# A change to a kernel

A Trainium2 kernel in Tile for eight cores. Each change is traced through the code before it is run; then its result is given, and at the end why.

## The inputs

From the reference program:

~~~python
kernel_name = 'mk_metaformer_d1_conv_nchw384_r4_7182b7'
~~~

The reference program's inputs, by name, type and shape, before any split over the cores:

~~~text
x: bfloat16 [32, 96, 56, 56]
L0_conv_Wf: bfloat16 [384, 96]
L0_conv_bf: bfloat16 [384]
L0_conv_Wv: bfloat16 [384, 96]
L0_conv_bv: bfloat16 [384]
L0_conv_Wp: bfloat16 [96, 384]
L0_conv_bp: bfloat16 [96]
L0_conv_sim_alpha: bfloat16 [1]
L0_conv_sim_beta: bfloat16 [1]
L0_ffn_W1: bfloat16 [384, 96]
L0_ffn_b1: bfloat16 [384]
L0_ffn_W2: bfloat16 [96, 384]
L0_ffn_b2: bfloat16 [96]
~~~

## The kernel

This version passes the check below.

~~~python
import ml_dtypes
import numpy as np
import concourse.bass as bass
import concourse.tile as tile
from concourse import mybir
from concourse.libnrt import PhysicalAddress, get_dma_mask_from_physical, logical_to_physical_core_id
BF = mybir.dt.bfloat16
F32 = mybir.dt.float32
F16 = mybir.dt.float16
I32 = mybir.dt.int32
I16 = mybir.dt.int16
AF = mybir.ActivationFunctionType
OP = mybir.AluOpType
X = mybir.AxisListType.X
NR = 8
NT = 1568
NQ = 784
TW = 112
GROUPS = list(range(8))
MAGIC = 0x5F3759DF
NTN = 8
B_AT = {6: [(0, 0.3)], 7: [(1, 0.3)], 8: [(2, 0.0), (3, 0.5)], 9: [(4, 0.0), (5, 0.5)], 10: [(6, 0.2), (7, 0.5)]}
C_AT = {8: [(0, 0.1)], 9: [(1, 0.1), (2, 0.4)], 10: [(3, 0.0), (4, 0.1), (5, 0.2)], 11: [(6, 0.0), (7, 0.5)]}
def input_shard_spec():
    return {"x": (None, None, "hbm", None)}
def _bf_table():
    cols = {}
    parts = []
    at = 0
    def put(name, arr):
        nonlocal at
        full = np.zeros((128, arr.shape[1]), np.float32)
        full[: arr.shape[0]] = arr
        cols[name] = (at, at + arr.shape[1])
        at += arr.shape[1]
        parts.append(full)
    put("ident", np.eye(128))
    pool = np.zeros((TW, 7, 16))
    for i in range(7):
        for k in range(TW):
            row, col = 4 * i + k // 28, k % 28
            pool[k, i, (row // 7) * 4 + col // 7] = 1.0
    put("pool", pool.reshape(TW, -1))
    head = np.zeros((128, 3, 8))
    for j in range(3):
        for p in range(128):
            head[p, j, (128 * j + p) // 48] = 1.0
    put("head", head.reshape(128, -1))
    sel = np.zeros((96, 255))
    sel[:, 127] = 1.0
    put("sel", sel)
    put("ones", np.ones((128, 128)))
    return np.concatenate(parts, 1).astype(ml_dtypes.bfloat16), cols
def _f32_table():
    ind1 = np.zeros((128, 76), np.float32)
    ind1[:76] = 1.0 / (76 * 96)
    ind2 = np.zeros((128, 96), np.float32)
    for o in range(95):
        for k in range(95):
            if o // 19 == k // 19:
                ind2[k, o] = 1.0 / (19 * 384)
    return np.concatenate([np.eye(128, dtype=np.float32), ind1, ind2, np.ones((128, 128), np.float32)], 1)
def _sel_table():
    t = np.zeros((8, NR, 2), np.float32)
    for p in range(8):
        for r in range(NR):
            img = 4 * r + p // 2
            g = img // 6
            lo = (4 * r) // 6
            if g < 5:
                t[p, r, g - lo] = 1.0
    return t.reshape(8, NR * 2)
def kernel(tc, ins, outs):
    nc = tc.nc
    out_d = outs[0]
    bft, bcol = _bf_table()
    cb_d = nc.inline_tensor(bft)
    cf_d = nc.inline_tensor(_f32_table())
    cs_d = nc.inline_tensor(_sel_table())
    one_d = nc.inline_tensor(np.ones((1, NT), ml_dtypes.bfloat16))
    scr = nc.dram_tensor("ln_scr", [2 * NR, 28, 56], BF, kind="Internal")
    recv = nc.dram_tensor("recv_buf", [NR, 8, 96, NT], BF, kind="Internal")
    pid_sp = nc.sync.partition_id()
    from contextlib import ExitStack
    with ExitStack() as es:
        es.enter_context(nc.allow_low_precision(reason="bf16 data"))
        es.enter_context(nc.allow_non_contiguous_dma(reason="small weights"))
        const = es.enter_context(tc.sbuf_pool(name="const", bufs=1))
        work = es.enter_context(tc.sbuf_pool(name="work", bufs=2))
        small = es.enter_context(tc.sbuf_pool(name="small", bufs=3))
        keep = es.enter_context(tc.sbuf_pool(name="keep", bufs=1))
        big = es.enter_context(tc.psum_pool(name="big", bufs=2))
        lps = es.enter_context(tc.psum_pool(name="lps", bufs=1))
        smp = es.enter_context(tc.psum_pool(name="smp", bufs=2))
        def bigt():
            return big.tile([128, 1024], F32, name="ps_big")
        def lt():
            return lps.tile([128, 1024], F32, name="ps_l")
        def trt():
            return smp.tile([128, 512], F32, name="ps_sm")[:].bitcast(BF)
        def smt():
            return smp.tile([128, 512], F32, name="ps_sm")
        cb = const.tile([128, bft.shape[1]], BF, name="cb")
        nc.sync.dma_start(out=cb[:], in_=cb_d[:, :])
        c = lambda n: cb[:, bcol[n][0]:bcol[n][1]]
        ident = c("ident")
        poolind = c("pool").rearrange("p (i m) -> p i m", m=16)
        headind = c("head").rearrange("p (j h) -> p j h", h=8)
        sel = c("sel")
        ones = c("ones")
        def load_x(r, after=None):
            xt = keep.tile([96, NT], BF, name=f"xt{r}")
            q = pid_sp // 2
            src = ins["x"][bass.ds(q + 4 * r, 1), :, :, :].rearrange("o c h w -> (o c) (h w)")
            if after is not None:
                nc.vector.tensor_copy(xt[0:1, 0:1], after[0:1, 0:1])
            nc.sync.dma_start(out=xt[:], in_=src)
            return xt
        xts = [None] * NR
        xts[0] = load_x(0)
        wf = const.tile([48, 8, 97], BF, name="wf")
        wv = const.tile([48, 8, 97], BF, name="wv")
        nc.sync.dma_start(out=wf[:, :, 0:96], in_=ins["L0_conv_Wf"][:, :].rearrange("(h p) c -> p h c", p=48))
        nc.scalar.dma_start(out=wf[:, :, 96], in_=ins["L0_conv_bf"][:].rearrange("(h p) -> p h", p=48))
        cf = const.tile([128, 128 + 76 + 96 + 128], F32, name="cf")
        nc.sync.dma_start(out=cf[:], in_=cf_d[:, :])
        identf, ind1, ind2, onesf = cf[:, 0:128], cf[:, 128:204], cf[:, 204:300], cf[:, 300:428]
        nc.sync.dma_start(out=wv[:, :, 0:96], in_=ins["L0_conv_Wv"][:, :].rearrange("(h p) c -> p h c", p=48))
        nc.scalar.dma_start(out=wv[:, :, 96], in_=ins["L0_conv_bv"][:].rearrange("(h p) -> p h", p=48))
        wp = const.tile([96, 384], BF, name="wp")
        nc.sync.dma_start(out=wp[:], in_=ins["L0_conv_Wp"][:, :])
        w1 = const.tile([76, 5, 96], BF, name="w1")
        nc.sync.dma_start(out=w1[:], in_=ins["L0_ffn_W1"][0:380, :].rearrange("(g p) c -> p g c", p=76))
        w2 = const.tile([96, 384], BF, name="w2")
        nc.sync.dma_start(out=w2[:], in_=ins["L0_ffn_W2"][:, :])
        W1T = const.tile([97, 384], BF, name="W1T")
        nc.scalar.dma_start(out=W1T[96:97, :], in_=ins["L0_ffn_b1"][:].unsqueeze(0))
        vec = const.tile([128, 4], BF, name="vec")
        nc.scalar.dma_start(out=vec[0:96, 0:1], in_=ins["L0_conv_bp"][:].unsqueeze(1))
        nc.scalar.dma_start(out=vec[0:96, 1:2], in_=ins["L0_ffn_b2"][:].unsqueeze(1))
        nc.scalar.dma_start(out=vec[:, 2:3], in_=ins["L0_conv_sim_alpha"][:].unsqueeze(0).to_broadcast([128, 1]))
        nc.scalar.dma_start(out=vec[:, 3:4], in_=ins["L0_conv_sim_beta"][:].unsqueeze(0).to_broadcast([128, 1]))
        selt = const.tile([128, NR * 2], F32, name="selt")
        nc.sync.dma_start(out=selt[:], in_=cs_d[bass.ds(pid_sp, 1), :].to_broadcast([128, NR * 2]))
        bp = const.tile([96, 1], F32, name="bp")
        nc.vector.tensor_copy(bp[:], vec[0:96, 0:1])
        b2 = const.tile([96, 1], F32, name="b2")
        nc.vector.tensor_copy(b2[:], vec[0:96, 1:2])
        alpha = const.tile([128, 1], F32, name="alpha")
        nc.vector.tensor_copy(alpha[:], vec[:, 2:3])
        hbeta = const.tile([128, 1], F32, name="hbeta")
        nc.vector.tensor_scalar(hbeta[:], vec[:, 3:4], 0.5, None, op0=OP.mult)
        NB = 2
        xnq = [const.tile([97, NT + 16], BF, name=f"xnq{i}") for i in range(NB)]
        xnT = [const.tile([112, 14 * 98 + 32], BF, name=f"xnT{i}") for i in range(NB)]
        sqb = [const.tile([128, 3, NT + 16], BF, name=f"sqb{i}") for i in range(1)]
        tnb = [const.tile([97, NT], BF, name=f"tnb{i}") for i in range(NTN)]
        bdb = [const.tile([97, 1032], BF, name=f"bdb{i}") for i in range(2)]
        pmb = [const.tile([128, 128], BF, name=f"pmb{i}") for i in range(2)]
        nc.gpsimd.memset(sqb[0][:, :, NT:], 0.0)
        for i in range(NB):
            nc.vector.memset(xnq[i][:, NT:], 0.0)
            nc.sync.dma_start(out=xnq[i][96:97, 0:NT], in_=one_d[:, :])
            nc.gpsimd.memset(xnT[i][:, 13 * 98:], 0.0)
            nc.gpsimd.memset(xnT[i][:, :].rearrange("p (a b) -> p a b", b=2)[:, 48:686:49, 1], 0.0)
        for i in range(2):
            nc.gpsimd.memset(bdb[i][:], 0.0)
            nc.gpsimd.memset(pmb[i][:, 96:], 0.0)
        for i in range(NTN):
            nc.sync.dma_start(out=tnb[i][96:97, :], in_=one_d[:, :])
        WfT = const.tile([97, 384], BF, name="WfT")
        Qm = const.tile([97, 8, 128], BF, name="Qm")
        MT = const.tile([97, 8, 97], BF, name="MT")
        W2T = const.tile([128, 3, 96], BF, name="W2T")
        def center(w, np_, ng, name):
            s = small.tile([np_, ng], F32, name=f"cs_{name}")
            nc.vector.tensor_reduce(s[:], w, axis=X, op=OP.add)
            nc.vector.tensor_scalar(s[:], s[:], -1.0 / 96, None, op0=OP.mult)
            nc.vector.tensor_tensor(w, w, s[:].unsqueeze(2).to_broadcast([np_, ng, 96]), op=OP.add)
        def prep_f():
            center(wf[:, :, 0:96], 48, 8, "wf")
            tr = trt()
            for h in range(8):
                nc.tensor.transpose(tr[0:97, h * 48:h * 48 + 48], wf[:, h, :], ident[0:48, 0:48])
            nc.scalar.copy(WfT[:], tr[0:97, 0:384])
            ps = bigt()
            for h in range(8):
                nc.tensor.matmul(ps[0:97, h * 128:h * 128 + 97], wf[:, h, :], wf[:, h, :], start=True, stop=True)
            nc.vector.memset(Qm[:, :, 97:], 0.0)
            nc.scalar.copy(Qm[:, :, 0:97], ps[0:97, :].rearrange("p (h c) -> p h c", h=8)[:, :, 0:97])
        def prep_v():
            center(wv[:, :, 0:96], 48, 8, "wv")
            tr = trt()
            for h in range(8):
                nc.tensor.transpose(tr[0:48, h * 96:h * 96 + 96], wp[:, h * 48:h * 48 + 48], ident[0:96, 0:96])
            wpT = const.tile([48, 8, 96], BF, name="wpT")
            nc.scalar.copy(wpT[:].rearrange("p h o -> p (h o)"), tr[0:48, 0:768])
            ps = bigt()
            for h in range(8):
                nc.tensor.matmul(ps[0:97, h * 128:h * 128 + 96], wv[:, h, :], wpT[:, h, :], start=True, stop=True)
            nc.gpsimd.memset(MT[:, :, 96:97], 0.0)
            nc.gpsimd.memset(MT[96:97, :, 96:97], 1.0)
            nc.scalar.copy(MT[:, :, 0:96], ps[0:97, :].rearrange("p (h c) -> p h c", h=8)[:, :, 0:96])
        def prep_ffn():
            rs1 = small.tile([76, 5], F32, name="rs1")
            nc.vector.tensor_reduce(rs1[:], w1[:], axis=X, op=OP.add)
            ps = smt()
            nc.tensor.matmul(ps[0:76, 0:5], ind1[0:76, :], rs1[:], start=True, stop=True)
            mn1 = small.tile([76, 5], F32, name="mn1")
            nc.vector.tensor_copy(mn1[:], ps[0:76, 0:5])
            z1 = work.tile([76, 5, 96], F32, name="z1", bufs=1)
            nc.vector.tensor_tensor(z1[:], w1[:], mn1[:].unsqueeze(2).to_broadcast([76, 5, 96]), op=OP.subtract)
            s1 = const.tile([76, 5, 96], BF, name="s1w")
            nc.scalar.activation(s1[:], z1[:], AF.Sign)
            center(s1[:], 76, 5, "w1")
            tr = trt()
            for g in range(5):
                nc.tensor.transpose(tr[0:96, g * 76:g * 76 + 76], s1[:, g, :], ident[0:76, 0:76])
            nc.scalar.copy(W1T[0:96, 0:380], tr[0:96, 0:380])
            nc.vector.memset(W1T[0:96, 380:384], 0.0)
            rs2 = small.tile([96, 1], F32, name="rs2")
            nc.vector.tensor_reduce(rs2[:], w2[:], axis=X, op=OP.add)
            ps = smt()
            nc.tensor.matmul(ps[0:96, 0:1], ind2[0:96, :], rs2[:], start=True, stop=True)
            mn2 = small.tile([96, 1], F32, name="mn2")
            nc.vector.tensor_scalar(mn2[:], ps[0:96, 0:1], -1.0, None, op0=OP.mult)
            s2 = const.tile([96, 384], BF, name="s2w")
            nc.scalar.activation(s2[:], w2[:], AF.Sign, bias=mn2[:])
            tr = trt()
            for j in range(3):
                nc.tensor.transpose(tr[:, j * 96:j * 96 + 96], s2[:, j * 128:j * 128 + 128], ident[0:96, 0:96])
            nc.scalar.copy(W2T[:].rearrange("p j o -> p (j o)"), tr[:, 0:288])
            nc.vector.memset(W2T[:, :, 95:96], 0.0)
        def rsqrt(v, shape, name, out=None):
            n = shape
            y = small.tile(n, F32, name=f"rq_y{name}")
            a = small.tile(n, F32, name=f"rq_a{name}")
            full = tuple(slice(None) for _ in n)
            vi, yi = v.bitcast(I32), y[full].bitcast(I32)
            nc.vector.tensor_scalar(yi, vi, 1, None, op0=OP.logical_shift_right)
            nc.vector.tensor_scalar(yi, yi, -1.0, float(MAGIC), op0=OP.mult, op1=OP.add)
            for it in range(2):
                nc.vector.tensor_tensor(a[full], y[full], y[full], op=OP.mult)
                nc.vector.scalar_tensor_tensor(a[full], a[full], -0.5, v, op0=OP.mult, op1=OP.mult)
                dst = y[full] if (it == 0 or out is None) else out
                nc.vector.scalar_tensor_tensor(dst, a[full], 1.5, y[full], op0=OP.add, op1=OP.mult)
            return y
        def ln_stats(srcs, slots, eps, eng, nm):
            n = 28 * len(srcs)
            sqs = []
            for src in srcs:
                sq = work.tile([96, NT], BF, name="lnsq")
                if eng is None:
                    nc.vector.tensor_tensor(sq[:, 0:1120], src[:, 0:1120], src[:, 0:1120], op=OP.mult)
                    nc.gpsimd.tensor_tensor(sq[:, 1120:], src[:, 1120:], src[:, 1120:], op=OP.mult)
                elif eng is nc.scalar:
                    nc.scalar.activation(sq[:], src, AF.Square)
                else:
                    eng.tensor_tensor(sq[:], src, src, op=OP.mult)
                sqs.append(sq[:])
            st = smt()
            for c0, group in ((56, sqs), (0, srcs)):
                for k, src in enumerate(group):
                    for j in range(28):
                        R = 28 * k + j
                        nc.tensor.matmul(st[:, c0:c0 + 56], sel[0:96, 127 - R:255 - R], src[:, j * 56:j * 56 + 56],
                                         start=R == 0, stop=R == n - 1)
            m2 = small.tile([n, 56], F32, name="m2")
            nc.scalar.activation(m2[:], st[0:n, 0:56], AF.Square, scale=1.0 / 96)
            v = small.tile([n, 56], F32, name="var")
            nc.vector.scalar_tensor_tensor(v[:], st[0:n, 56:112], 1.0 / 96, m2[:], op0=OP.mult, op1=OP.subtract)
            nc.vector.tensor_scalar(v[:], v[:], 0.0, eps, op0=OP.max, op1=OP.add)
            rb = small.tile([n, 56], BF, name="rbf")
            rsqrt(v[:], [n, 56], "ln", out=rb[:])
            for k, slot in enumerate(slots):
                nc.sync.dma_start(out=scr[slot, :, :], in_=rb[28 * k:28 * k + 28, :])
        def ln_load(slot, nm):
            bc = work.tile([96, NT], BF, name="lnbc" + nm, bufs=3 if nm == "a" else 2)
            nc.sync.dma_start(out=bc[:], in_=scr[slot, :, :].rearrange("a b -> (a b)").unsqueeze(0).to_broadcast([96, NT]))
            return bc
        def mm784(ps, M, lhsT, rhs, **kw):
            nc.tensor.matmul(ps[0:M, 0:512], lhsT, rhs[:, 0:512], **kw)
            nc.tensor.matmul(ps[0:M, 512:784], lhsT, rhs[:, 512:784], **kw)
        def local_max(pm, np_, name):
            m = small.tile([np_, 1], F32, name=f"lm_{name}")
            nc.vector.tensor_reduce(m[:], pm, axis=X, op=OP.max)
            ps = smt()
            nc.tensor.transpose(ps[0:1, 0:np_], m[:], identf[0:np_, 0:np_])
            o = keep.tile([1, 1], F32, name=f"lmo_{name}")
            nc.vector.tensor_reduce(o[:], ps[0:1, 0:np_], axis=X, op=OP.max)
            return o
        e1 = [keep.tile([1, 8, 1], F32, name=f"e1_{r}") for r in range(NR)]
        e2 = [keep.tile([1, 8, 1], F32, name=f"e2_{r}") for r in range(NR)]
        SG1 = keep.tile([128, 5], F32, name="SG1")
        SG2 = keep.tile([128, 5], F32, name="SG2")
        tts, y2s, hs = [None] * NR, [None] * NR, [None] * NR
        bc1, bc2, a1out, rns = [None] * NR, [None] * NR, [None] * NR, [None] * NR
        def stage_a0(rs, eng=nc.gpsimd):
            ln_stats([xts[r][:] for r in rs], [2 * r for r in rs], 1e-6, eng, "a")
        def stage_a1(r):
            xt = xts[r]
            bc = bc1[r]
            xq = xnq[r % NB]
            v = lambda a: a.rearrange("c (a q b) -> c q a b", q=2, b=28)
            for q in range(2):
                nc.vector.tensor_tensor(xq[0:96, q * NQ:(q + 1) * NQ].rearrange("c (a b) -> c a b", b=28),
                                        v(xt[:])[:, q], v(bc[:])[:, q], op=OP.mult)
            yield
            xT = xnT[r % NB]
            tr = bigt()[:].bitcast(BF)
            for i in range(14):
                o = (i // 7) * 1024 + (i % 7) * 98
                nc.tensor.transpose(tr[:, o:o + 97], xq[0:97, i * TW:i * TW + 128], ident[0:97, 0:97])
            nc.scalar.copy(xT[:, 0:14 * 98].rearrange("p (q i c) -> p q i c", q=2, c=98)[:, :, :, 0:97],
                           tr[0:112, :].rearrange("p (q f) -> p q f", q=2)[:, :, 0:686]
                           .rearrange("p q (i c) -> p q i c", c=98)[:, :, :, 0:97])
            yield
            ps = smt()
            for q in range(2):
                for i in range(7):
                    k = (7 * q + i) * 98
                    nc.tensor.matmul(ps[:, q * 16:q * 16 + 16], xT[:, k:k + 128], poolind[0:112, i, :],
                                     start=i == 0, stop=i == 6)
            xp = small.tile([97, 32], BF, name="xp")
            nc.scalar.activation(xp[:], ps[0:97, 0:32], AF.Copy, scale=1.0 / 49)
            yield
            ps = smt()
            for h in range(8):
                nc.tensor.matmul(ps[:, h * 32:h * 32 + 32], Qm[:, h, :], xp[:], start=True, stop=True)
            gs = small.tile([97, 8, 32], F32, name="gs")
            nc.scalar.copy(gs[:].rearrange("p h m -> p (h m)"), ps[0:97, 0:256])
            yield
            prod = small.tile([97, 32, 8], BF, name="prod")
            nc.vector.tensor_tensor(prod[:].rearrange("p m h -> p h m"), gs[:],
                                    xp[:].unsqueeze(1).to_broadcast([97, 8, 32]), op=OP.mult)
            ps = smt()
            for q in range(2):
                nc.tensor.matmul(ps[:, q:q + 1], prod[:, q * 16:q * 16 + 16, :].rearrange("p m h -> p (m h)"),
                                 ones[0:97, 0:1], start=True, stop=True)
            yield
            ssq = small.tile([128, 2], F32, name="ssq")
            nc.vector.tensor_scalar(ssq[:], ps[:, 0:2], 1e-24, None, op0=OP.max)
            rs = rsqrt(ssq[:], [128, 2], "g")
            yield
            D = small.tile([128, 2, 128], F32, name="D")
            for q in range(2):
                nc.vector.tensor_scalar(D[:, q, :], identf, rs[:, q:q + 1], alpha[:], op0=OP.mult, op1=OP.mult)
            ps = smt()
            nc.tensor.matmul(ps[:, 0:256], onesf, D[:].rearrange("p q k -> p (q k)"), start=True, stop=True)
            gt = small.tile([97, 32, 8], mybir.dt.float16, name="gt")
            nc.vector.tensor_tensor(gt[:], gs[:].rearrange("p h m -> p m h"),
                                    ps[0:97, 0:256].rearrange("p (m h) -> p m h", h=8), op=OP.mult)
            a1out[r] = (xp, gt)
            yield
        def stage_a1d(r):
            sq = sqb[0]
            xq = xnq[r % NB]
            for j in range(3):
                for s in range(2):
                    ps = bigt()
                    mm784(ps, 128, WfT[:, j * 128:(j + 1) * 128], xq[0:97, s * NQ:(s + 1) * NQ], start=True, stop=True)
                    nc.scalar.activation(sq[:, j, s * NQ:(s + 1) * NQ], ps[:, 0:784], AF.Square)
                    yield
            ps = smt()
            for i in range(14):
                for j in range(3):
                    nc.tensor.matmul(ps[:, i * 8:i * 8 + 8], sq[:, j, i * TW:i * TW + 128], headind[:, j, :],
                                     start=j == 0, stop=j == 2)
            nv = small.tile([112, 112], F32, name="nv")
            nc.vector.tensor_scalar(nv[:], ps[0:112, 0:112], 1e-24, None, op0=OP.max)
            rn = rsqrt(nv[:], [112, 112], "n")
            rns[r] = rn[:]
            yield
        def stage_a2(r):
            xp, gt = a1out[r]
            rn = rns[r]
            xq, xT, xt = xnq[r % NB], xnT[r % NB], xts[r]
            tt = tts[r] = xt
            mx = small.tile([112, 14, 8], F32, name="mx")
            mks = []
            for q in range(2):
                L = lt()
                for i in range(7):
                    k = (7 * q + i) * TW
                    nc.tensor.matmul(L[:, i * 128:i * 128 + 128], xq[0:97, k:k + 128],
                                     gt[:, q * 16:q * 16 + 16, :].rearrange("p m h -> p (m h)"), start=True, stop=True)
                Lv = L[0:112, 0:896].rearrange("p (i m h) -> p i m h", m=16, h=8)
                mq = mx[:, 7 * q:7 * q + 7, :]
                nc.vector.tensor_reduce(mq, Lv.rearrange("p i m h -> p i h m"), axis=X, op=OP.max)
                mk = work.tile([112, 7, 16, 8], BF, name="mk")
                nc.vector.tensor_tensor(mk[:], Lv, mq.unsqueeze(2).to_broadcast([112, 7, 16, 8]), op=OP.is_equal)
                mks.append(mk)
                yield
            co = small.tile([112, 112], F32, name="co")
            nc.vector.tensor_tensor(co[:], mx[:].rearrange("p i h -> p (i h)"), rn, op=OP.mult)
            th = small.tile([112, 112], F32, name="th")
            nc.scalar.activation(th[:], co[:], AF.Tanh, scale=0.5, bias=hbeta[0:112, :])
            sim = small.tile([112, 14, 8], BF, name="sim")
            nc.vector.tensor_scalar(sim[:].rearrange("p i h -> p (i h)"), th[:], 0.5, 0.5, op0=OP.mult, op1=OP.add)
            Ss = []
            for q in range(2):
                S = work.tile([112, 7, 16, 8], BF, name="S")
                nc.vector.tensor_tensor(
                    S[:], mks[q][:], sim[:, 7 * q:7 * q + 7, :].unsqueeze(2).to_broadcast([112, 7, 16, 8]), op=OP.mult)
                Ss.append(S[:].rearrange("p i m h -> p i (m h)"))
            yield
            v = lambda a: a.rearrange("c (a q b) -> c q a b", q=2, b=28)
            STs = []
            for q in range(2):
                Sf = Ss[q]
                ps = smt()
                for i in range(7):
                    k = (7 * q + i) * 98
                    nc.tensor.matmul(ps[:, 0:128], xT[:, k:k + 128], Sf[:, i, :], start=i == 0, stop=i == 6)
                bdv = bdb[q][:].rearrange("p (h k) -> p h k", k=129)[:, :, 0:128].rearrange("p h (m e) -> p h m e", e=8)[:, :, :, 0]
                nc.vector.tensor_tensor(bdv, ps[0:97, 0:128].rearrange("p (m h) -> p h m", h=8),
                                        xp[:, q * 16:q * 16 + 16].unsqueeze(1).to_broadcast([97, 8, 16]), op=OP.add)
                tr = lt()[:].bitcast(BF)
                for i in range(7):
                    nc.tensor.transpose(tr[:, i * TW:i * TW + TW], Sf[:, i, :], ident[0:112, 0:112])
                ST = work.tile([128, NQ], BF, name="ST")
                nc.scalar.copy(ST[:], tr[:, 0:NQ])
                STs.append(ST)
                yield
            for q in range(2):
                ST, bd = STs[q], bdb[q]
                ps = smt()
                for h in range(8):
                    nc.tensor.matmul(ps[:, 0:97], bd[:, h * 128:h * 128 + 128], MT[:, h, :], start=h == 0, stop=h == 7)
                ri = small.tile([128, 1], F32, name="ri")
                nc.vector.reciprocal(ri[:], ps[:, 96:97])
                pm = pmb[q]
                nc.scalar.activation(pm[:, 0:96], ps[:, 0:96], AF.Copy, scale=ri[:])
                ps = lt()
                xv = v(xt[:])[:, q]
                nc.tensor.matmul(ps[0:96, 0:512], pm[:, 0:96], ST[:, 0:512], start=True, stop=False)
                nc.tensor.matmul(ps[0:96, 0:504], ident[0:96, 0:96], xv[:, 0:18], start=False, stop=False)
                nc.tensor.matmul(ps[0:96, 504:512], ident[0:96, 0:96], xv[:, 18, 0:8], start=False, stop=True)
                nc.tensor.matmul(ps[0:96, 512:784], pm[:, 0:96], ST[:, 512:784], start=True, stop=False)
                nc.tensor.matmul(ps[0:96, 512:532], ident[0:96, 0:96], xv[:, 18, 8:28], start=False, stop=False)
                nc.tensor.matmul(ps[0:96, 532:784], ident[0:96, 0:96], xv[:, 19:28], start=False, stop=True)
                nc.scalar.activation(xv, ps[0:96, 0:784].rearrange("c (a b) -> c a b", b=28), AF.Identity, bias=bp[:])
                yield
        def stage_l2(r):
            ln_stats([tts[r][:]], [2 * r + 1], 1e-5, None, "b")
            bc2[r] = ln_load(2 * r + 1, "b")
        def stage_a3(r, cc):
            tt = tts[r]
            bc = bc2[r]
            tn = tnb[r % NTN]
            nc.gpsimd.tensor_tensor(tn[0:96, :], tt[:], bc[:], op=OP.mult)
            yield
            pm = small.tile([128, 6], F32, name="pm1")
            for s in range(2):
                for j in range(3):
                    ps = bigt()
                    mm784(ps, 128, W1T[:, j * 128:(j + 1) * 128], tn[:, s * NQ:(s + 1) * NQ], start=True, stop=True)
                    nc.vector.tensor_reduce(pm[:, 2 * j + s:2 * j + s + 1], ps[:, 0:784], axis=X, op=OP.max,
                                            apply_absolute_value=True)
                    yield
            o = local_max(pm[:], 128, f"a{r}")
            inc = cc.remote_dma_broadcast_einops(e1[r][:], o[:], remote_sem=cc.sems[r], repeat="R p f -> S p R f")
            cc.wait_inc(cc.sems[r], inc, acquire=[e1[r][:]])
            yield
        def group_scale(g, e, SG, name):
            pieces = []
            lo, hi = 12 * g, 12 * g + 12
            for r in range(NR):
                a, b = max(lo, 8 * r), min(hi, 8 * r + 8)
                if a < b:
                    pieces.append((r, a - 8 * r, b - 8 * r))
            t = small.tile([1, 4], F32, name=f"gm_{name}")
            for k, (r, a, b) in enumerate(pieces):
                nc.vector.tensor_reduce(t[:, k:k + 1], e[r][:, a:b, 0], axis=X, op=OP.max)
            gm = small.tile([1, 4], F32, name=f"gs_{name}")
            nc.vector.tensor_reduce(gm[:, 0:1], t[:, 0:len(pieces)], axis=X, op=OP.max)
            nc.vector.tensor_scalar(gm[:, 1:2], gm[:, 0:1], 1e-5, None, op0=OP.add)
            nc.vector.tensor_scalar(gm[:, 2:3], gm[:, 0:1], 1e-30, None, op0=OP.max)
            rc = small.tile([1, 2], F32, name=f"gr_{name}")
            nc.vector.reciprocal(rc[:], gm[:, 1:3])
            nc.vector.tensor_scalar(rc[:, 1:2], rc[:, 1:2], 128.0 - 1e-5, None, op0=OP.mult)
            sc = small.tile([1, 1], F32, name=f"gc_{name}")
            nc.vector.scalar_tensor_tensor(sc[:], rc[:, 0:1], 128.0, rc[:, 1:2], op0=OP.mult, op1=OP.min)
            ps = smt()
            nc.tensor.matmul(ps[:, 0:1], onesf[0:1, :], sc[:], start=True, stop=True)
            nc.vector.tensor_copy(SG[:, g:g + 1], ps[:, 0:1])
        def round_scale(r, SG, name):
            lo, hi = (4 * r) // 6, (4 * r + 3) // 6
            if lo == hi:
                return SG[:, lo:lo + 1]
            t = small.tile([128, 1], F32, name=f"rsc_{name}")
            nc.vector.tensor_scalar(t[:], SG[:, lo:lo + 1], selt[:, 2 * r:2 * r + 1], None, op0=OP.mult)
            if hi < 5:
                nc.vector.scalar_tensor_tensor(t[:], SG[:, hi:hi + 1], selt[:, 2 * r + 1:2 * r + 2], t[:],
                                               op0=OP.mult, op1=OP.add)
            return t[:]
        def stage_b(r, cc):
            s1 = round_scale(r, SG1, "b")
            tn = tnb[r % NTN]
            y2 = keep.tile([96, NT], BF, name=f"y2_{r}")
            y2s[r] = y2
            pm = small.tile([96, 2], F32, name="pm2")
            for s in range(2):
                hq = work.tile([128, 3, NQ], BF, name="hq")
                for j in range(3):
                    ps = bigt()
                    mm784(ps, 128, W1T[:, j * 128:(j + 1) * 128], tn[:, s * NQ:(s + 1) * NQ], start=True, stop=True)
                    nc.scalar.activation(hq[:, j, :], ps[:, 0:784], AF.Gelu, scale=s1)
                    yield
                ps = bigt()
                for j in range(3):
                    mm784(ps, 96, W2T[:, j, :], hq[:, j, :], start=j == 0, stop=j == 2)
                if r < 4:
                    nc.scalar.activation(y2[:, s * NQ:(s + 1) * NQ], ps[0:96, 0:784], AF.Identity, bias=b2[:])
                else:
                    nc.vector.tensor_scalar(y2[:, s * NQ:(s + 1) * NQ], ps[0:96, 0:784], b2[:], None, op0=OP.add)
                nc.vector.tensor_reduce(pm[:, s:s + 1], y2[:, s * NQ:(s + 1) * NQ], axis=X, op=OP.max,
                                        apply_absolute_value=True)
                yield
            o = local_max(pm[:], 96, f"b{r}")
            sem = cc.sems[NR + r]
            inc = cc.remote_dma_broadcast_einops(e2[r][:], o[:], remote_sem=sem, repeat="R p f -> S p R f")
            cc.wait_inc(sem, inc, acquire=[e2[r][:]])
            yield
        def stage_c(r, cc):
            s2 = round_scale(r, SG2, "c")
            ot = y2s[r]
            nc.vector.tensor_scalar(ot[:], y2s[r][:], s2[0:96], None, op0=OP.mult)
            (nc.gpsimd if r < 5 else nc.vector).tensor_tensor(ot[:], ot[:], tts[r][:], op=OP.add)
            sem = cc.sems[2 * NR + r]
            for arm in tc.SwitchCoreId([mybir.EngineType.Pool], n=128):
                rank = arm.logical % 8
                pa0 = None
                me = arm.pa
                root = PhysicalAddress.from_phys(logical_to_physical_core_id(arm.logical - rank), node_id=arm.node_id_4)
                if rank:
                    mask = get_dma_mask_from_physical(me.phys, root.phys)
                    cc.remote_dma(recv[r, rank, :, :], ot[:], remote_sem=sem, pid=root.pnc, routing_id=root.rid,
                                  dma_engine_mask=mask)
                else:
                    tot = 0
                    for k in range(1, 8):
                        ph = logical_to_physical_core_id(arm.logical + k)
                        tot += bin(get_dma_mask_from_physical(ph, me.phys)).count("1")
                    cc.wait_inc(sem, tot, acquire=[recv[r, :, :, :]])
            dst = out_d[4 * r, :, 0:28, :].rearrange("c h w -> c (h w)")
            nc.sync.dma_start(out=dst, in_=ot[:], cond=pid_sp == 0)
            for k in range(1, 8):
                img, half = 4 * r + k // 2, k % 2
                dst = out_d[img, :, 28 * half:28 * half + 28, :].rearrange("c h w -> c (h w)")
                nc.sync.dma_start(out=dst, in_=recv[r, k, :, :], cond=pid_sp == 0)
        with tc.collective(replica_groups=[GROUPS], sems=3 * NR,
                           shared_outs=[*[e[:] for e in e1], *[e[:] for e in e2], recv[:, :, :, :]]) as cc:
            def weave(gens):
                live = [[g[0], 0, g[1], g[2] if len(g) > 2 else 0.0] for g in gens]
                while live:
                    live.sort(key=lambda t: t[3] + (1 - t[3]) * t[1] / t[2])
                    t = live[0]
                    try:
                        next(t[0])
                        t[1] += 1
                    except StopIteration:
                        live.remove(t)
            def chain(*gs):
                for g in gs:
                    yield from g()
            scaled = set()
            def later_b(b):
                for g in sorted({(4 * b) // 6, min((4 * b + 3) // 6, 4)}):
                    if ("1", g) not in scaled:
                        scaled.add(("1", g))
                        group_scale(g, e1, SG1, "1")
                yield
                yield from stage_b(b, cc)
            def later_c(b):
                for g in sorted({(4 * b) // 6, min((4 * b + 3) // 6, 4)}):
                    if ("2", g) not in scaled:
                        scaled.add(("2", g))
                        group_scale(g, e2, SG2, "2")
                stage_c(b, cc)
                yield
            def sched(t):
                gens, dense = [], []
                if 0 <= t - 1 < NR:
                    gens.append((stage_a2(t - 1), 7))
                if 0 <= t < NR:
                    gens.append((stage_a1(t), 7))
                weave(gens)
                if 3 <= t + 1 < NR:
                    bc1[t + 1] = ln_load(2 * t + 2, "a")
                if 0 <= t - 1 < NR:
                    stage_l2(t - 1)
                if 0 <= t < NR:
                    dense.append((stage_a1d(t), 7))
                if 0 <= t - 2 < NR:
                    dense.append((stage_a3(t - 2, cc), 9, 0.6))
                for r, at in B_AT.get(t, []):
                    dense.append((later_b(r), 11, at))
                for r, at in C_AT.get(t, []):
                    dense.append((later_c(r), 1, at))
                weave(dense)
            stage_a0([0], nc.vector)
            bc1[0] = ln_load(0, "a")
            prep_f()
            for r in range(1, 4):
                xts[r] = load_x(r)
            stage_a0([1], nc.scalar)
            stage_a0([2, 3], nc.scalar)
            for r in range(1, 3):
                bc1[r] = ln_load(2 * r, "a")
            prep_v()
            for r in range(4, NR):
                xts[r] = load_x(r, bc1[0])
            for t in range(12):
                sched(t)
                if t == 0:
                    prep_ffn()
                if t == 1:
                    stage_a0([4, 5])
                if t == 2:
                    stage_a0([6, 7])
~~~

## The check

Each version is built for the chip and then run in the instruction-level simulator with its race detector on. The run must end, and the outputs must be finite and agree with the reference within bounds. A version can fail by a data race, a semaphore race, a deadlock, NaN or inf, wrong values, a read of memory that it has not written, or a refusal by the build. The simulator fills memory that was never written with NaN and refuses most reads of bytes that still belong to an earlier tile. Tile gives a tile its slot at its first write; tiles of one tag take their slots in the order in which the code first writes them, while other ready work may be reordered; a deadlock over slots is found when the kernel is built.

## Change 1, to the kernel above

~~~diff
--- before.py
+++ after.py
@@ -19,8 +19,9 @@
 GROUPS = list(range(8))
 MAGIC = 0x5F3759DF
 NTN = 8
-B_AT = {6: [(0, 0.3)], 7: [(1, 0.3)], 8: [(2, 0.0), (3, 0.5)], 9: [(4, 0.0), (5, 0.5)], 10: [(6, 0.2), (7, 0.5)]}
-C_AT = {8: [(0, 0.1)], 9: [(1, 0.1), (2, 0.4)], 10: [(3, 0.0), (4, 0.1), (5, 0.2)], 11: [(6, 0.0), (7, 0.5)]}
+B_AT = {6: [(0, 0.5)], 7: [(1, 0.5)], 8: [(2, 0.3)], 9: [(3, 0.0), (4, 0.3), (5, 0.6)], 10: [(6, 0.0), (7, 0.4)]}
+C_AT = {8: [(0, 0.1)], 9: [(1, 0.1), (2, 0.3)], 10: [(3, 0.1), (4, 0.3), (5, 0.5)], 11: [(6, 0.0), (7, 0.5)]}
+PEB = 7
 def input_shard_spec():
     return {"x": (None, None, "hbm", None)}
 def _bf_table():
@@ -78,6 +79,10 @@
     cf_d = nc.inline_tensor(_f32_table())
     cs_d = nc.inline_tensor(_sel_table())
     one_d = nc.inline_tensor(np.ones((1, NT), ml_dtypes.bfloat16))
+    rs_np = np.zeros((28, 28, 96), np.float32)
+    for j in range(28):
+        rs_np[j, j] = 1.0
+    rs_d = nc.inline_tensor(rs_np.reshape(28, -1).astype(ml_dtypes.bfloat16))
     scr = nc.dram_tensor("ln_scr", [2 * NR, 28, 56], BF, kind="Internal")
     recv = nc.dram_tensor("recv_buf", [NR, 8, 96, NT], BF, kind="Internal")
     pid_sp = nc.sync.partition_id()
@@ -150,6 +155,8 @@
         nc.vector.tensor_copy(alpha[:], vec[:, 2:3])
         hbeta = const.tile([128, 1], F32, name="hbeta")
         nc.vector.tensor_scalar(hbeta[:], vec[:, 3:4], 0.5, None, op0=OP.mult)
+        rowsel = const.tile([28, 28, 96], BF, name="rowsel")
+        nc.sync.dma_start(out=rowsel[:].rearrange("p a b -> p (a b)"), in_=rs_d[:, :])
         NB = 2
         xnq = [const.tile([97, NT + 16], BF, name=f"xnq{i}") for i in range(NB)]
         xnT = [const.tile([112, 14 * 98 + 32], BF, name=f"xnT{i}") for i in range(NB)]
@@ -272,6 +279,8 @@
             nc.vector.tensor_scalar(v[:], v[:], 0.0, eps, op0=OP.max, op1=OP.add)
             rb = small.tile([n, 56], BF, name="rbf")
             rsqrt(v[:], [n, 56], "ln", out=rb[:])
+            if not slots:
+                return rb
             for k, slot in enumerate(slots):
                 nc.sync.dma_start(out=scr[slot, :, :], in_=rb[28 * k:28 * k + 28, :])
         def ln_load(slot, nm):
@@ -303,7 +312,7 @@
             xq = xnq[r % NB]
             v = lambda a: a.rearrange("c (a q b) -> c q a b", q=2, b=28)
             for q in range(2):
-                nc.vector.tensor_tensor(xq[0:96, q * NQ:(q + 1) * NQ].rearrange("c (a b) -> c a b", b=28),
+                (nc.gpsimd if r >= 3 else nc.vector).tensor_tensor(xq[0:96, q * NQ:(q + 1) * NQ].rearrange("c (a b) -> c a b", b=28),
                                         v(xt[:])[:, q], v(bc[:])[:, q], op=OP.mult)
             yield
             xT = xnT[r % NB]
@@ -442,13 +451,26 @@
                 nc.scalar.activation(xv, ps[0:96, 0:784].rearrange("c (a b) -> c a b", b=28), AF.Identity, bias=bp[:])
                 yield
         def stage_l2(r):
+            if r >= PEB:
+                rb = ln_stats([tts[r][:]], [], 1e-5, nc.vector, "b")
+                tn = tnb[r % NTN]
+                for s in range(2):
+                    ps = bigt()
+                    for j in range(14):
+                        o = 56 * j if j < 9 else 512 + 56 * (j - 9)
+                        nc.tensor.matmul(ps[0:96, o:o + 56], rowsel[:, 14 * s + j, :], rb[:], start=True, stop=True)
+                    for lo, hi, o in ((0, 504, 0), (504, 784, 512)):
+                        nc.vector.tensor_tensor(tn[0:96, s * NQ + lo:s * NQ + hi], tts[r][:, s * NQ + lo:s * NQ + hi],
+                                                ps[0:96, o:o + hi - lo], op=OP.mult)
+                return
             ln_stats([tts[r][:]], [2 * r + 1], 1e-5, None, "b")
             bc2[r] = ln_load(2 * r + 1, "b")
         def stage_a3(r, cc):
             tt = tts[r]
             bc = bc2[r]
             tn = tnb[r % NTN]
-            nc.gpsimd.tensor_tensor(tn[0:96, :], tt[:], bc[:], op=OP.mult)
+            if r < PEB:
+                nc.gpsimd.tensor_tensor(tn[0:96, :], tt[:], bc[:], op=OP.mult)
             yield
             pm = small.tile([128, 6], F32, name="pm1")
             for s in range(2):
@@ -528,28 +550,30 @@
             nc.vector.tensor_scalar(ot[:], y2s[r][:], s2[0:96], None, op0=OP.mult)
             (nc.gpsimd if r < 5 else nc.vector).tensor_tensor(ot[:], ot[:], tts[r][:], op=OP.add)
             sem = cc.sems[2 * NR + r]
+            gather(r, cc, ot, sem, [k for k in range(1, 8) if r < NR - 1 or k < 4])
+            dst = out_d[4 * r, :, 0:28, :].rearrange("c h w -> c (h w)")
+            nc.sync.dma_start(out=dst, in_=ot[:], cond=pid_sp == 0)
+        def gather(r, cc, src, sem, ranks):
+            lo, hi = ranks[0], ranks[-1] + 1
             for arm in tc.SwitchCoreId([mybir.EngineType.Pool], n=128):
                 rank = arm.logical % 8
-                pa0 = None
                 me = arm.pa
                 root = PhysicalAddress.from_phys(logical_to_physical_core_id(arm.logical - rank), node_id=arm.node_id_4)
-                if rank:
+                if rank in ranks:
                     mask = get_dma_mask_from_physical(me.phys, root.phys)
-                    cc.remote_dma(recv[r, rank, :, :], ot[:], remote_sem=sem, pid=root.pnc, routing_id=root.rid,
+                    cc.remote_dma(recv[r, rank, :, :], src[:], remote_sem=sem, pid=root.pnc, routing_id=root.rid,
                                   dma_engine_mask=mask)
-                else:
+                elif rank == 0:
                     tot = 0
-                    for k in range(1, 8):
+                    for k in ranks:
                         ph = logical_to_physical_core_id(arm.logical + k)
                         tot += bin(get_dma_mask_from_physical(ph, me.phys)).count("1")
-                    cc.wait_inc(sem, tot, acquire=[recv[r, :, :, :]])
-            dst = out_d[4 * r, :, 0:28, :].rearrange("c h w -> c (h w)")
-            nc.sync.dma_start(out=dst, in_=ot[:], cond=pid_sp == 0)
-            for k in range(1, 8):
+                    cc.wait_inc(sem, tot, acquire=[recv[r, lo:hi, :, :]])
+            for k in ranks:
                 img, half = 4 * r + k // 2, k % 2
                 dst = out_d[img, :, 28 * half:28 * half + 28, :].rearrange("c h w -> c (h w)")
                 nc.sync.dma_start(out=dst, in_=recv[r, k, :, :], cond=pid_sp == 0)
-        with tc.collective(replica_groups=[GROUPS], sems=3 * NR,
+        with tc.collective(replica_groups=[GROUPS], sems=3 * NR + 1,
                            shared_outs=[*[e[:] for e in e1], *[e[:] for e in e2], recv[:, :, :, :]]) as cc:
             def weave(gens):
                 live = [[g[0], 0, g[1], g[2] if len(g) > 2 else 0.0] for g in gens]
@@ -561,9 +585,9 @@
                         t[1] += 1
                     except StopIteration:
                         live.remove(t)
-            def chain(*gs):
+            def chain(gs):
                 for g in gs:
-                    yield from g()
+                    yield from g
             scaled = set()
             def later_b(b):
                 for g in sorted({(4 * b) // 6, min((4 * b + 3) // 6, 4)}):
@@ -588,17 +612,23 @@
                 weave(gens)
                 if 3 <= t + 1 < NR:
                     bc1[t + 1] = ln_load(2 * t + 2, "a")
-                if 0 <= t - 1 < NR:
+                if 0 <= t - 1 < NR - 1:
                     stage_l2(t - 1)
                 if 0 <= t < NR:
                     dense.append((stage_a1d(t), 7))
-                if 0 <= t - 2 < NR:
-                    dense.append((stage_a3(t - 2, cc), 9, 0.6))
-                for r, at in B_AT.get(t, []):
-                    dense.append((later_b(r), 11, at))
+                if 0 <= t - 2 < NR - 1:
+                    dense.append((stage_a3(t - 2, cc), 9, 0.6 if t < NR else 0.0))
+                bs = B_AT.get(t, [])
+                if bs:
+                    dense.append((chain([later_b(r) for r, _ in bs]), 11 * len(bs), bs[0][1]))
                 for r, at in C_AT.get(t, []):
                     dense.append((later_c(r), 1, at))
                 weave(dense)
+                if t == NR:
+                    stage_l2(t - 1)
+                    for _ in stage_a3(t - 1, cc):
+                        pass
+                    gather(NR - 1, cc, tts[NR - 1], cc.sems[3 * NR], [4, 5, 6, 7])
             stage_a0([0], nc.vector)
             bc1[0] = ln_load(0, "a")
             prep_f()
~~~

### Trace

1. Inventory, in diff order.
   - `B_AT`/`C_AT` re-timed; `PEB = 7`.
   - `rs_np`/`rs_d`: a DRAM constant [28, 2688] bf16. `rowsel`: const tile [28, 28, 96] bf16, 5376 B per partition.
   - `ln_stats` returns `rb` when `slots` is empty.
   - `stage_a1`: the multiply into `xnq` goes to GpSimd for r >= 3.
   - `stage_l2(7)`: broadcast through the PE into `ps_big`, product into `tnb[7]`. `stage_a3` skips its multiply for r = 7.
   - `stage_c` is split; new `gather` takes a rank list, a source and a semaphore. Round 7 uses ranks 1..3 with sem 23; ranks 4..7 use `tts[7]` and `sems[24]`.
   - `sems=3 * NR + 1`; `chain` takes a list; `sched` moves round 7's l2 and a3 to the end of t = 8 and adds the second gather there.

2. Schedule: is every `e1` and `e2` filled, in code order, before a `group_scale` reads it?
   - `group_scale(g)` reads columns 12g..12g+12, eight per round. g=0 reads rounds 0,1; g=1 reads 1,2; g=2 reads 3,4; g=3 reads 4,5; g=4 reads 6,7.
   - B: b0 at t=6 needs e1[0], e1[1] (a3 at t=2, 3). b1 at t=7 needs e1[2] (t=4). b3 and b4 at t=9 need up to e1[5] (t=7). b6 at t=10 needs e1[6] (t=8) and e1[7] (tail of t=8). All precede.
   - C: c0 at t=8 needs e2[0], e2[1] from b0 and b1 at t=6, 7. c1 and c2 at t=9 need e2[2] (t=8). c3 to c5 at t=10 need e2[3..5] (t=9). c6 and c7 at t=11 need e2[6], e2[7] (t=10). All filled one trip earlier.

3. `chain([later_b(r) for r, _ in bs])` builds generators whose bodies run only on `next`, so at t=9 b3, b4, b5 run in sequence. Only one `stage_b` is then alive, and `hq` (2 slots), `pm2` and `rsc_b` (3 each) are held by no more users than before. Each `bigt()` or `smt()` is consumed before the next yield. No slot cycle results.

4. Does the round 7 guard drop or double anything? At t=8, `0 <= t - 1 < NR - 1` is 7 < 7, false, and the `t == NR` branch calls `stage_l2(7)` once. `stage_a3(t-2)` covers rounds 0..6 for t=2..8; at t=9, 7 < 7 is false. Round 7 runs once, after `weave(gens)` has run `stage_a2(7)`, so `tts[7]` is final.

5. New PE broadcast.
   - `ln_stats([tts[7][:]], [], 1e-5, nc.vector, "b")`: n = 28, the `else` branch squares on VectorE, and `rb` is [28, 56], written whole by `rsqrt(..., out=rb[:])`.
   - The matmul has lhsT [28, 96] and rhs [28, 56], both from partition 0, out [96, 56]. `rs_np[j, j] = 1.0` selects row 14s+j, so each output partition receives rb[14s+j, :].
   - The statistics put row j at pixels j*56..j*56+56; half s starts at pixel 784s = 56*14s. Indices agree.
   - Offsets: j=8 gives 448..504, j=9 gives 512..568, j=13 gives 736..792. None crosses column 512, the bank edge.

6. Does `start=True` on nine matmuls in one bank spoil earlier columns? By the Trainium skill's PSUM page, `first_mm` clears bits over the bank, not data, and nothing accumulates here. Data stays.
   The reads 0:504 and 512:792 are exactly the written columns, and their widths 504 and 280 match the `tn` slices 0:504 and 504:784. The gap 504:512 is not read. Each product has one PSUM input, on VectorE, with a bf16 SBUF output.

7. `tnb[7]`: rows 0:96 get both halves in `stage_l2`; row 96 comes from `one_d`. `stage_a3` reads `tn` with 97 rows, all written. `bc = bc2[r]` is None for round 7 but unused under `if r < PEB`. The PE passes one bf16 times 1.0 into fp32, so values match the old broadcast.

8. GpSimd multiply in `stage_a1`: output `xnq`, inputs `xt` and `bc`, all SBUF bf16, legal there. Later PE readers are on another engine, so the tile dependency gives a wait. `lnbca` has 3 slots; bc1[3] at t=2 reuses the slot of bc1[0], whose readers (a1(0) and the `load_x` copies) are traced earlier.
   Could Pool block behind a `wait_inc` in a cycle? Each wait ahead of these multiplies in the code needs broadcasts that every core issues earlier in the same program; the work behind it is not what produces them. Acyclic.

9. Ranks 4..7 of round 7 now send `tts[7]` rather than `ot`: is that the same value? Their images are 30 and 31, and img // 6 = 5. `_sel_table` writes only `if g < 5`, so `selt[:, 14:16]` is 0 there. `round_scale(7)`: lo = 4, hi = 5, `hi < 5` false, so the scale is SG1/SG2 column 4 times 0. Then `ot` = 0*y2 + tts = tts with finite y2. Equal. Ranks 1..3 (images 28, 29) have g = 4 and still send `ot`.

10. Semaphores. Sem 23 on the root receives ranks 1..3, and `tot` sums masks over `ranks` = [1, 2, 3]. Sem 24 receives ranks 4..7, summed over [4..7]. Index 24 exists because 25 are requested. No wait can be met by the other set.
   Acquired slices are recv[7, 1:4] and recv[7, 4:8], and the output DMAs read exactly k in `ranks`. For r < 7, recv[r, 1:8] covers k = 1..7. Row 0 was never written nor read.

11. Outputs of round 7: rank 0 from `ot`, k=1..3 from the first list, k=4..7 from the second. Each is written once. `tts[7]` has no writer after t=8, so the remote read conflicts with nothing; `stage_c(7)` only reads it.

12. Deadlock in the early gather? Root's Pool waits at the tail of t=8. The senders reach it after waits on broadcasts that the root issued before its own wait. SyncE blocks on the root's recv DMA, but nothing the senders need follows it. Some arms are now empty (ranks 4..7 in one gather, 1..3 in the other); how an empty arm is built is not printed.

13. Space: const about 74.5 KB with `rowsel`, keep 51.3, work 43.6, small 25.0, about 194 KB in all, against 208 KiB (about 213 KB). Margin about 18 KB. PSUM tags and slots are unchanged: 4 + 2 + 2 banks.

14. Weighing: no fault was found. The riskiest new access is the send of `tts[7]` in place of `ot`, closed by `if g < 5` in `_sel_table` together with the rank-split `tot`. The empty switch arms and the partial acquires leave some doubt. The forecast is a pass.

Verdict before the run: it passes the check (chance of passing: 83 in 100).

### Result

The version passed the check.

## Why change 1 passed

A near version deadlocked:

~~~text
concourse.bass_interp.DeadlockException: Deadlock detected!
Tile hq_4741 (needed by I-4745, InstActivation from kernel.py::530) is waiting for a slot of tag 'hq' (without tag= or offset=, a tile's tag is its name) of pool 'work' (bufs=2); all of that tag's slots are held by hq_4712, hq_4734.
Tile ps_big_4754 (needed by I-4755, InstMatmult from kernel.py::291) is waiting for a slot of tag 'ps_big' (without tag= or offset=, a tile's tag is its name) of pool 'big' (bufs=2); all of that tag's slots are held by ps_big_4742, ps_big_4750.
If the tiles on a line above must be live at the same time, raise bufs= for their tag or give some of them another tag.
[cut]
~~~

From that version to this one:

~~~diff
--- before.py
+++ after.py
@@ -586,7 +586,7 @@
                     except StopIteration:
                         live.remove(t)
-            def chain(*gs):
+            def chain(gs):
                 for g in gs:
-                    yield from g()
+                    yield from g
             scaled = set()
             def later_b(b):
@@ -619,6 +619,7 @@
                 if 0 <= t - 2 < NR - 1:
                     dense.append((stage_a3(t - 2, cc), 9, 0.6 if t < NR else 0.0))
-                for r, at in B_AT.get(t, []):
-                    dense.append((later_b(r), 11, at))
+                bs = B_AT.get(t, [])
+                if bs:
+                    dense.append((chain([later_b(r) for r, _ in bs]), 11 * len(bs), bs[0][1]))
                 for r, at in C_AT.get(t, []):
                     dense.append((later_c(r), 1, at))
~~~

The fragile place is tag `hq`, with two slots in pool `work`. Each `stage_b` writes an `hq` over three yields and frees it only after the W2 matmuls of its fourth. `B_AT` puts three rounds at t=9: `[(3, 0.0), (4, 0.3), (5, 0.6)]`. The line `chain([later_b(r) for r, _ in bs])` with `yield from g` runs them one after another, so one `stage_b` is alive and two slots suffice.

The near version gave `weave` three separate `later_b`. By its keys, round 5's first `hq` write (about 0.636) follows the second-half `hq` of rounds 3 and 4 and precedes round 3's W2 step (8/11, about 0.727). The message shows that: `hq_4741` waits while `hq_4712` and `hq_4734` hold the slots, likely those of rounds 3 and 4. Both `ps_big` slots are held too: `ps_big_4742` and `ps_big_4750` are likely round 5's PSUM tiles, whose Gelu has no `hq` to write into. `ps_big_4754`, likely round 4's next tile, then finds no slot, and the W2 matmuls that would free an `hq` come later in the tag's order.

The rule, slots in order of first write, comes from the check's text. The kernel before the change wove separate `later_b` too, but at most two at a time, one `hq` each.

The trace in hindsight. The forecast was right, and step 3 decided it: "Only one `stage_b` is then alive".

Step 2 is false in "All filled one trip earlier": `c0` at t=8 reads `e2[0]`, filled at t=6, two trips earlier; the order still holds. Step 3's "Each `bigt()` or `smt()` is consumed before the next yield" holds for `stage_b`, but read of the whole kernel it is false: in `stage_a1` the `ps` of the `prod` matmuls is read by `ssq` only after a yield. That code is the same as before the change. Step 12 is false in "Root's Pool waits at the tail of t=8": `cc.wait_inc` with its default only declares the count, and the later reads of the acquired `recv` slices wait. The same fact answers the question in step 8.

Step 14 ranked the send of `tts[7]` as the riskiest; the near run shows the interleaving was. Step 12 left the empty arms open; the build and the simulator accepted them, as they did the partial acquires doubted in step 14. A chip was not run.

To carry over. When a schedule table puts more woven generators into one trip, count how many hold a tile of one tag between yields and compare that with its `bufs`, including the PSUM tiles whose evacuation writes into it.
